# A change to a kernel

A Trainium2 kernel in raw Bass. Each change is traced through the code before it is run; then its result is given, and at the end why.

## The inputs

The reference program's inputs, by name, type and shape:

~~~text
L0_attn_x: float32 [8, 256, 128]
L0_attn_Wqkv: float32 [128, 384]
L0_attn_bqkv: float32 [384]
L0_attn_Wout: float32 [128, 128]
L0_attn_bout: float32 [128]
L0_attn_omega: float32 [2, 16, 8, 32]
L0_attn_quad_nodes: float32 [2]
L0_attn_quad_weights: float32 [2]
L0_ffn_wqkv: float32 [2, 128, 1536]
L0_ffn_q_scale: float32 [2, 64]
L0_ffn_k_scale: float32 [2, 64]
L0_ffn_wo: float32 [2, 512, 128]
L0_ffn_ln_g: float32 [2, 128]
L0_ffn_ln_b: float32 [2, 128]
L0_ffn_w1: float32 [2, 128, 682]
L0_ffn_b1: float32 [2, 682]
L0_ffn_w2: float32 [2, 341, 128]
L0_ffn_b2: float32 [2, 128]
~~~

## The kernel

This version passes the check below. Parts that the changes do not touch are left out, as marked.

~~~python
from contextlib import ExitStack
import concourse.bass as bass
import numpy as np
from concourse import mybir
P = 128
F32 = mybir.dt.float32
BF16 = mybir.dt.bfloat16
ALU = mybir.AluOpType
ACT = mybir.ActivationFunctionType
AXX = mybir.AxisListType.X
BATCH, SEQ, CH = 8, 256, 128
TILES = BATCH * SEQ // P
UPS = SEQ // P
DEPTH = 2
A_HEADS, A_DIM, A_M, A_R = 16, 8, 32, 2
# ... lines 16 to 21 left out
HEADS, DIM, WIN = 8, 64, 64
INNER = HEADS * DIM
HP = HEADS // 2
QK_SCALE = -8.0
KEYS = 2 * WIN
VCOL = DIM + 1
MASKED = 1e30
HID = CH * 4 * 2 // 3
# ... lines 30 to 63 left out
def build(nc, x, Wqkv, bqkv, Wout, bout, omega, nodes, weights, wqkv, q_scale, k_scale, wo, ln_g, ln_b,
          w1, b1, w2, b2, c_rot_cos, c_rot_sin, c_masks, c_ident, c_causal, c_owner, c_node, out):
    with ExitStack() as ctx:
        def sb(name, shape, dt=F32):
            return ctx.enter_context(nc.sbuf_tensor(name, shape, dt))
        def sem(name):
            return ctx.enter_context(nc.semaphore(name))
        x1 = sb("x1", [P, TILES, CH])
        xs = sb("xs", [P, TILES, CH + HALF])
        xc = xs[:, :, 0:CH]
        ident = sb("ident", [P, P])
# ... lines 75 to 78 left out
        rot_cos = sb("rot_cos", [P, UPS, 2, DIM])
        rot_sin = sb("rot_sin", [P, UPS, 2, DIM])
        masks_f = sb("masks_f", [P, 2, 2, KEYS])
        masks = sb("masks", [P, 2, 2, HP, KEYS], BF16)
        a_wqkv = sb("a_wqkv", [P, 3 * CH])
        a_bqkv = sb("a_bqkv", [P, 3 * CH])
        a_wout = sb("a_wout", [P, CH])
        a_bout = sb("a_bout", [P, CH])
# ... lines 87 to 91 left out
        feat_bias = sb("feat_bias", [P, 2])
        feat_ends = sb("feat_ends", [P, 2])
        power = sb("power", [P, 4])
# ... lines 95 to 103 stand in the diff
        zeros = sb("zeros", [P, 512])
        a_none = sb("a_none", [P, 1])
        xn = sb("xn", [P, TILES, CH])
        xnT_all = sb("xnT_all", [P, TILES, P])
        a_qk = sb("a_qk", [P, 2, UPS, 2 * CH])
        a_sq = sb("a_sq", [P, UPS, 2 * CH])
        a_qkn = sb("a_qkn", [P, UPS, 2 * CH])
        a_qkT = sb("a_qkT", [P, 2, 2, SEQ])
        a_exp = sb("a_exp", [P, 2, 4 * SEQ])
        a_f = sb("a_f", [P, 2, 4 * SEQ])
        a_S = sb("a_S", [P, 2, 4, SEQ + P])
        a_vz = sb("a_vz", [P, 3, UPS, A_HEADS, QUAD])
        a_oT = sb("a_oT", [P, 2, GROUPS, SEQ])
# ... lines 117 to 123 stand in the diff
        t_cos = sb("t_cos", [P, DEPTH * UPS, 2, DIM])
        t_sin = sb("t_sin", [P, DEPTH * UPS, 2, DIM])
        hT = sb("hT", [P, 2, SEQ + 1])
        b_sq = sb("b_sq", [P, 2 * INNER])
        b_ss = sb("b_ss", [P, 2 * HEADS])
        b_rn = sb("b_rn", [P, 2 * HEADS])
        b_qk_rot = sb("b_qk_rot", [P, 2 * INNER])
        b_ra = sb("b_ra", [P, 2 * INNER])
        b_rb = sb("b_rb", [P, 2 * INNER])
        b_qT = sb("b_qT", [P, HP, P])
        b_kT = sb("b_kT", [P, HP, 2 * UPS, WIN])
        b_v = sb("b_v", [P, UPS, HEADS, VCOL])
        b_vb = sb("b_vb", [P, UPS, HEADS, VCOL])
        b_mx = sb("b_mx", [P, HEADS])
        b_p = sb("b_p", [P, HEADS, KEYS])
        b_pT = sb("b_pT", [P, HEADS, P])
        b_rs = sb("b_rs", [P, HEADS])
        b_o = sb("b_o", [P, HEADS, DIM])
        b_oT = sb("b_oT", [P, HP, P])
        c_w1 = sb("c_w1", [P, 2, HCH * P])
        c_w2 = sb("c_w2", [P, HCH, CH])
# ... lines 145 to 161 left out
        wide = [ctx.enter_context(nc.psum_tensor(f"wide{i}", [P, 1024], F32)) for i in range(3)]
        bank = [ctx.enter_context(nc.psum_tensor(f"bank{i}", [P, 512], F32)) for i in range(2)]
# ... lines 164 to 171 left out
        attn_w_loaded = sem("attn_w_loaded")
# ... lines 173 to 187 left out
        a_var = [sem("a_var_out"), sem("a_var_in2")]
# ... lines 189 to 204 left out
        feat_exp = sem("feat_exp")
# ... lines 206 to 217 left out
        ay_sb = sem("ay_sb")
# ... lines 219 to 222 left out
        q_rot = sem("q_rot")
# ... lines 224 to 227 left out
        hT_ps = sem("hT_ps")
        hT_sb = sem("hT_sb")
        q_ps = sem("q_ps")
        k_ps = sem("k_ps")
        sqq_sb = sem("sqq_sb")
        sqk_sb = sem("sqk_sb")
# ... lines 234 to 272 left out
        ATTN_LOADS = 2
# ... lines 274 to 278 left out
        PARTS = BATCH
        STEPS_B = TILES
        STEPS_C = BATCH
        block = ctx.enter_context(nc.Block())
        def xt(buf, b, u=0, n=1):
            return buf[:, bass.ds(b * UPS + u, n), :]
        def normed_home(m):
# ... lines 286 to 291 stand in the diff
            return 1 if g else 2
        def flat(t):
            return t.rearrange("p a c -> p (a c)")
        def one(buf, b, u):
            return flat(xt(buf, b, u))
        @block.sync
        def _(sp):
            xv = x.rearrange("b (u p) c -> p (b u) c", p=P)
            def x_load(i, lo, hi):
                sp.dma_start(x1[:, lo:hi, :], xv[:, lo:hi, :]).then_inc(x_loaded[i], 16)
# ... lines 302 to 305 left out
            sp.dma_start(ident[:], c_ident).then_inc(ident_loaded, 16)
# ... lines 307 to 321 left out
            def attn_weights(l):
                if l:
                    sp.wait_ge(wo_ps, l * STEPS_B)
                sp.dma_start(b_wqkv[:], wqkv[l]).then_inc(attn_w_loaded, 16)
                sp.dma_start(b_wo[:], wo[l].rearrange("(k p) n -> p k n", p=P)).then_inc(attn_w_loaded, 16)
            def ffn_weights(l):
# ... lines 328 to 334 left out
                for g in range(2):
                    sp.dma_start(c_w1[:, g, 0:HID], w1[l][:, g * HID:(g + 1) * HID]).then_inc(ffn_w_loaded, 16)
                    for c in range(HCH):
                        n = P if c < HCH - 1 else HLAST
                        at = g * HID + c * P
                        sp.dma_start(c_b1[0:n, g, c:c + 1], b1[l][at:at + n].unsqueeze(1)).then_inc(ffn_w_loaded, 16)
# ... lines 341 to 346 left out
            def values_beside(l, i):
# ... lines 348 to 353 left out
                for here, at in ((slice(0, WIN), u), (slice(WIN, P), 1 - u)):
                    sp.dma_start(b_vb[here, u], b_v[here, at]).then_inc(vb_sb, 16)
            def shifted(l, i):
# ... lines 357 to 361 left out
                sp.dma_start(xs[1:P, i, CH:], xs[0:P - 1, i, HALF:CH]).then_inc(shifted_sb, 16)
                if u:
                    sp.dma_start(xs[0:1, i, CH:], xs[P - 1:P, i - 1, HALF:CH]).then_inc(shifted_sb, 16)
# ... lines 365 to 375 left out
            for f in range(PARTS):
                here = slice(f * TILES // PARTS, (f + 1) * TILES // PARTS)
                sp.wait_ge(f_ready, f + 1)
                sp.dma_start(ov[:, here, :], f_y[:, here, :]).then_inc(out_stored, 16)
            sp.wait_ge(out_stored, PARTS * 16)
        @block.gpsimd
        def _(pool):
# ... lines 383 to 386 left out
            def inverse_root(out, x):
                shape = list(out.shape)
                G.tensor_tensor(x, x, power[:, 2:3].broadcast_to(shape), ALU.add)
                pool.drain()
                return G.tensor_tensor(out, x, power[:, 0:1].broadcast_to(shape), ALU.pow)
            def inverse_norm(out, x):
                G.tensor_tensor(out, x, power[:, 0:1].broadcast_to(list(out.shape)), ALU.pow)
                pool.drain()
# ... lines 395 to 401 stand in the diff
                inverse_norm(a_rn[:, b % 2], a_ss[:, b % 2]).then_inc(a_rn_ready, 1)
            def x_rstds(b):
                here = slice(b * UPS, (b + 1) * UPS)
                pool.wait_ge(x_var, b + 1)
                inverse_root(x_rstd[:, here], x_st2[:, here, 1]).then_inc(x_rstd_ready, 1)
            def tables(l):
                for u in range(UPS):
                    at = l * UPS + u
                    G.tensor_tensor(t_cos[:, at], rot_cos[:, u], qk_scale[:, l], ALU.mult).then_inc(tables_ready, 1)
                    for half in range(2):
                        here = slice(half * DIM // 2, (half + 1) * DIM // 2)
                        there = slice((1 - half) * DIM // 2, (2 - half) * DIM // 2)
                        G.tensor_tensor(t_sin[:, at, :, here], rot_sin[:, u, :, here],
                                        qk_scale[:, l, :, there], ALU.mult).then_inc(tables_ready, 1)
# ... lines 416 to 419 left out
            G.memset(xs[0:1, 0:TILES:UPS, CH:], 0.0).then_inc(edge_zeroed, 1)
            pool.wait_ge(root_in, 1)
            G.tensor_tensor(quad_t[:, 4], quad_t[:, 3], power[:, 1:2].broadcast_to([P, A_R]),
                            ALU.pow).then_inc(root_ready, 1)
# ... lines 424 to 430 stand in the diff
                    x_rstds(g + 3)
                if g + 2 < BATCH:
                    a_head_norms(g + 2)
                if g >= 2:
                    a_rstds(1, g - 2)
# ... lines 436 to 439 left out
            for l in range(DEPTH):
# ... lines 441 to 447 left out
                def b_step(k):
                    if k < TILES:
# ... lines 450 to 459 stand in the diff
                    G.tensor_tensor(xt(xc, b, 0, UPS), xt(xc, b, 0, UPS),
                                    c_b2[:].unsqueeze(1).broadcast_to([P, UPS, CH]), ALU.add).then_inc(xb_ready, 1)
# ... lines 462 to 464 left out
                def f_root(b):
                    here = slice(b * UPS, (b + 1) * UPS)
                    pool.wait_ge(f_var, b + 1)
                    inverse_root(f_rstd[:, here], f_st2[:, here, 1]).then_inc(f_rstd_ready, 1)
                    if b < BATCH - 3:
                        pool.drain()
                        G.tensor_tensor(f_shift[:, here], f_st2[:, here, 0], f_rstd[:, here],
                                        ALU.mult)
                        pool.drain()
                        G.tensor_scalar(f_shift[:, here], f_shift[:, here], -1.0, None,
                                        ALU.mult).then_inc(f_shift_ready, 1)
                def f_added(b):
                    here = slice(b * UPS, (b + 1) * UPS)
# ... lines 478 to 481 left out
                    G.tensor_tensor(f_y[:, here, :], f_y[:, here, :], x1[:, here, :], ALU.add).then_inc(f_ready, 1)
# ... lines 483 to 507 left out
        def _(act):
            def copy(dst, src):
                return nc.scalar.activation(dst, src, ACT.Copy)
# ... lines 511 to 514 left out
            def a_squares(b):
                act.wait_ge(aqk_sb, (b + 1) * UPS)
                act.wait_ge(a_ss_ready, b)
                nc.scalar.activation(a_sq[:], a_qk[:, b % 2], ACT.Square).then_inc(asq_sb, 1)
            def a_qkT_out(b):
                act.wait_ge(aqkT_ps, b + 1)
                copy(a_qkT[:, b % 2], bank[0][:].rearrange("p (a t) -> p a t", a=2)).then_inc(aqkT_sb, 1)
            def a_features_exp(t):
                act.wait_ge(feat_ps, t + 1)
                if t >= 2:
                    act.wait_ge(feat_clip, t - 1)
                nc.scalar.activation(a_exp[:, t % 2], wide[0][:], ACT.Exp, bias=feat_bias[:, 0:1]).then_inc(feat_exp, 1)
            def a_scores_off(t):
                act.wait_ge(aS_ps, t + 1)
                copy(a_S[:, t % 2, :, SEQ:SEQ + P],
                     wide[2][:, 0:512].rearrange("p (i t) -> p i t", t=P)).then_inc(aS_off, 1)
            def a_values_out(b, half):
                act.wait_ge(av_done, 2 * b + half + 1)
                if half == 0 and b >= 2:
                    act.wait_ge(ao_ps, b - 1)
                copy(a_oT[:, b % 2, 2 * half:2 * half + 2],
                     wide[2][:, 512:1024].rearrange("p (g t) -> p g t", t=SEQ)).then_inc(aoT_sb, 1)
            def a_turned_out(b):
                act.wait_ge(ao2_ps, b + 1)
                copy(a_oT2[:], bank[1][:, 0:SEQ]).then_inc(ao2_sb, 1)
            def a_step(g):
                for j in range(4):
# ... lines 542 to 554 left out
                    if j == 3 and 0 < g <= BATCH:
                        a_turned_out(g - 1)
                    if j == 3 and g + 3 < BATCH:
                        x_turned_out(g + 3)
            def x_turned_out(b):
                act.wait_ge(xnT_all_ps, b + 1)
                where = (wide[0][:, 0:SEQ], wide[0][:, 512:512 + SEQ], wide[2][:, 0:SEQ])[b] if b < 3 else bank[0][:, 0:SEQ]
                copy(xt(xnT_all, b, 0, UPS), where.rearrange("p (i t) -> p i t", t=P)).then_inc(xnT_all_sb, 1)
# ... lines 563 to 570 left out
            nc.scalar.activation(feat_ends[:], quad_t[:, 7], ACT.Exp).then_inc(feat_ends_exp, 1)
            a_qkT_out(0)
            a_squares(1)
# ... lines 574 to 598 stand in the diff
                    if m:
                        act.wait_ge(vb_sb, 32 * m)
                    each = bank[0][:].rearrange("p (h d) -> p h d", h=HEADS)
                    copy(b_v[:, i % UPS, :, 0:DIM], each).then_inc(v_sb, 1)
                def b_queries(i):
                    act.wait_ge(qT_ps, l * STEPS_B + i + 1)
                    copy(b_qT[:], wide[2][:, 512:1024].rearrange("p (k t) -> p k t", t=P)).then_inc(qT_sb, 1)
                def b_keys(i):
                    act.wait_ge(kT_ps, l * STEPS_B + i + 1)
                    copy(b_kT[:, :, i % UPS::UPS, :],
                         wide[2][:, 0:512].rearrange("p (k w t) -> p k w t", w=2, t=WIN)).then_inc(kT_sb, 1)
# ... lines 610 to 616 left out
                def b_weights_turned(i, half):
                    act.wait_ge(pT_ps, 2 * (l * STEPS_B + i) + half + 1)
                    where = bank[1][:] if half else wide[0][:, 512:1024]
                    copy(b_pT[:, half * HP:(half + 1) * HP], where.rearrange("p (h t) -> p h t", t=P)).then_inc(pT_sb, 1)
                def b_out_turned(i):
                    act.wait_ge(oT_ps, l * STEPS_B + i + 1)
                    copy(b_oT[:], bank[0][:].rearrange("p (k t) -> p k t", t=P)).then_inc(oT_sb, 1)
                def b_step(k):
                    if k < TILES:
                        b_shifted(k)
                    if 0 <= k - 3 < TILES:
                        b_weights_turned(k - 3, 1)
                    if 0 <= k - 4 < TILES:
                        b_out_turned(k - 4)
                    if k < TILES:
                        b_squares_q(k)
                    if 0 <= k - 2 < TILES:
                        b_exp(k - 2, 0)
                        b_exp(k - 2, 1)
                    if k < TILES:
                        b_squares_k(k)
                    if 0 <= k - 1 < TILES:
                        b_values(k - 1)
                        b_keys(k - 1)
                        b_queries(k - 1)
                    if 0 <= k - 2 < TILES:
                        b_weights_turned(k - 2, 0)
                def c_gelus(m):
# ... lines 645 to 647 left out
                    for c in range(HCH):
                        last = nc.scalar.activation(c_gelu[:, m % 2, c], wide[1][:, c * SEQ:(c + 1) * SEQ], ACT.Gelu,
# ... lines 650 to 655 left out
                def f_scaled(b):
                    act.wait_ge(f_shift_ready, b + 1)
                    for i in range(b * UPS, (b + 1) * UPS):
                        last = nc.scalar.activation(f_y[:, i], xc[:, i], ACT.Identity, bias=f_shift[:, i:i + 1],
# ... lines 660 to 663 left out
                        c_gelus(m + 1)
                    if ahead >= 2:
                        c_affine(m + 2)
# ... lines 667 to 679 stand in the diff
                        nc.scalar.activation(act_none[:], ident[:, 0:1], ACT.Exp)
                i = TILES - 1
                b_weights_turned(i, 1)
# ... lines 683 to 685 left out
                nc.scalar.activation(act_none[:], ident[:, 0:1], ACT.Gelu)
# ... lines 687 to 698 left out
        def _(dve):
            V = nc.vector
            def mult(out, a, b):
                return V.tensor_tensor(out, a, b, ALU.mult)
            def stats(tiles, st6, st2, own=True):
                if own:
                    dve.drain()
                for i, t in enumerate(tiles):
                    V.bn_stats(st6[:, i], t)
                dve.drain()
                for i in range(len(tiles)):
                    last = V.bn_aggr(st2[:, i], st6[:, i])
                return last
            def normalised(out, t, i, st2, rstd):
                return V.tensor_scalar(out, t, st2[:, i, 0:1], rstd[:, i:i + 1], ALU.subtract, ALU.mult)
            def then(ins):
                ins.then_inc(prep_dve, 1)
# ... lines 716 to 719 left out
            def x_stats(b):
                here = slice(b * UPS, (b + 1) * UPS)
                stats(x_tiles[here], x_st6[:, here], x_st2[:, here], own=False).then_inc(x_var, 1)
# ... lines 723 to 730 left out
            V.tensor_scalar(quad_t[:, 0], quad[:, 1], 1.0 / A_M, 2.0 ** -63, ALU.mult, ALU.max).then_inc(quad_logs_in, 1)
            then(V.tensor_scalar(quad_t[:, 2], quad[:, 1], 0.0, None, ALU.is_gt))
            V.tensor_scalar(quad_t[:, 3], quad[:, 0], 0.0, 2.0, ALU.max, ALU.mult).then_inc(root_in, 1)
            def x_normalised(b):
                dve.wait_ge(x_rstd_ready, b + 1)
                for i in range(b * UPS, (b + 1) * UPS):
                    normalised(xn[:, i], x1[:, i], i, x_st2, x_rstd).then_inc(xn_ready, 1)
            def a_biased(b):
                dve.wait_ge(aqkv_ps, b + 1)
                where = [wide[1][:, 0:512], wide[1][:, 512:1024]] if b == 1 else [bank[0][:], bank[1][:]]
                for u in range(UPS):
                    V.tensor_tensor(a_qk[:, b % 2, u], where[u][:, 0:2 * CH], a_bqkv[:, 0:2 * CH],
                                    ALU.add).then_inc(aqk_sb, 1)
                if b >= 3:
                    dve.wait_ge(av_done, 2 * (b - 2))
                for u in range(UPS):
                    V.tensor_tensor(a_vz[:, b % 3, u, :, 0:A_DIM],
                                    where[u][:, 2 * CH:3 * CH].rearrange("p (h d) -> p h d", d=A_DIM),
                                    a_bqkv[:, 2 * CH:3 * CH].rearrange("p (h d) -> p h d", d=A_DIM),
                                    ALU.add).then_inc(av_sb, 1)
            def a_squared_norms(b):
                dve.wait_ge(asq_sb, b + 1)
                V.tensor_reduce(out=a_ss[:, b % 2], in_=a_sq[:].rearrange("p u (h d) -> p (u h) d", d=A_DIM),
                                axis=AXX, op=ALU.add).then_inc(a_ss_ready, 1)
# ... lines 755 to 764 left out
            def a_features_clip(t):
                dve.wait_ge(feat_exp, t + 1)
                V.tensor_scalar(a_f[:, t % 2], a_exp[:, t % 2], feat_ends[:, 0:1], feat_ends[:, 1:2],
                                ALU.max, ALU.min).then_inc(feat_clip, 1)
            def a_scores_diag(t):
                dve.wait_ge(aS_ps, t + 1)
                mult(a_S[:, t % 2, :, 0:SEQ].rearrange("p i (a t) -> p i a t", t=P),
                     wide[1][:].rearrange("p (i a t) -> p i a t", i=4, t=P),
                     causal[:].unsqueeze(1).unsqueeze(1).broadcast_to([P, 4, 2, P])).then_inc(aS_diag, 1)
            def a_outputs(g):
                dve.wait_ge(ao_ps, g + 1)
                o_v = [bank[u][:].rearrange("p (h c) -> p h c", c=QUAD) for u in range(UPS)]
                for u in range(UPS):
                    V.tensor_scalar(a_den[:, 0, u].unsqueeze(2), o_v[u][:, :, A_DIM:A_DIM + 1],
                                    1e-6, None, ALU.max).then_inc(den_ready, 1)
                dve.wait_ge(den_ready, g * 3 + 2)
                V.reciprocal(a_den[:, 1], a_den[:, 0]).then_inc(den_ready, 1)
                dve.wait_ge(den_ready, g * 3 + 3)
                for u in range(UPS):
                    ins = mult(a_o[:, u].rearrange("p (r e d) -> p e r d", r=2, d=A_DIM),
                               o_v[u].rearrange("p (e r) c -> p e r c", r=2)[:, :, :, 0:A_DIM],
                               a_den[:, 1, u].rearrange("p (e r) -> p e r", r=2).unsqueeze(3).broadcast_to(
                                   [P, A_HEADS // 2, 2, A_DIM]))
# ... lines 788 to 808 stand in the diff
                    t = 4 * g + j
                    if j == 0 and 2 <= g < BATCH + 2:
                        a_projected(g - 2)
# ... lines 812 to 821 left out
                    if j == 2 and 2 <= g < BATCH + 2:
                        a_residual(g - 2)
                    if j == 3 and 1 <= g <= BATCH:
                        a_outputs(g - 1)
                    if j == 3 and 3 <= g < BATCH + 3:
                        a_input2(g - 3)
                    if t + 1 < 4 * BATCH:
                        a_features_clip(t + 1)
                    if t < 4 * BATCH:
                        a_scores_diag(t)
            def masks_set():
                V.tensor_copy(masks[:].rearrange("p a b k j -> p (a b) k j"),
                              masks_f[:].rearrange("p a b j -> p (a b) j").unsqueeze(2).broadcast_to([P, 4, HP, KEYS])
                              ).then_inc(masks_ready, 1)
                V.tensor_copy(ident_bf[:], ident[:]).then_inc(masks_ready, 1)
# ... lines 837 to 862 left out
            then(mult(feat_sel[:, 0], quad_t[:, 5], node_sel[:]))
            a_norms_inverted()
            a_normalised(0)
            then(mult(feat_sel[:, 1], quad_t[:, 1], node_sel[:]))
            then(V.tensor_reduce(out=feat_bias[:], in_=feat_sel[:], axis=AXX, op=ALU.add))
            V.tensor_scalar(quad_t[:, 7, 0:1], feat_bias[:, 1:2], -CLIP, None, ALU.add)
            then(V.tensor_scalar(quad_t[:, 7, 1:2], feat_bias[:, 1:2], CLIP, None, ALU.add))
# ... lines 870 to 873 left out
            then(mult(feat_sel[:, 0], quad_t[:, 2], node_sel[:]))
            then(V.tensor_reduce(out=feat_sel[:, 1, 0:1], in_=feat_sel[:, 0], axis=AXX, op=ALU.add))
            x_normalised(2)
            dve.wait_ge(feat_ends_exp, 1)
            then(mult(feat_ends[:], feat_ends[:], feat_sel[:, 1, 0:1].broadcast_to([P, 2])))
            V.tensor_copy(quad_t[:, 5], quad_t[:, 4]).then_inc(prep_done, 1)
            a_squared_norms(1)
            x_stats(3)
# ... lines 882 to 888 stand in the diff
                halves = "p (h b d) -> p h b d"
                def b_cosine(i, a):
                    m, at = l * STEPS_B + i, l * UPS + i % UPS
# ... lines 892 to 905 stand in the diff
                def b_squared_norms(i):
                    m = l * STEPS_B + i
                    dve.wait_ge(sqq_sb, m + 1)
                    dve.wait_ge(sqk_sb, m + 1)
                    V.tensor_reduce(out=b_ss[:], in_=b_sq[:].rearrange(heads, d=DIM),
                                    axis=AXX, op=ALU.add).then_inc(b_ss_ready, 1)
                def b_rotated(i):
                    m = l * STEPS_B + i
                    dve.wait_ge(q_rot, 2 * m + 2)
                    dve.wait_ge(k_rot, 2 * m + 2)
                    V.tensor_tensor(b_ra[:], b_ra[:], b_rb[:], ALU.add).then_inc(rot_sum, 1)
                def b_normalised(i):
# ... lines 918 to 922 left out
                    mult(b_qk_rot[:].rearrange(heads, d=DIM), b_ra[:].rearrange(heads, d=DIM),
                         b_rn[:].unsqueeze(2).broadcast_to([P, 2 * HEADS, DIM])).then_inc(rot_ready, 1)
# ... lines 925 to 934 left out
                def b_sums_inverted(i):
                    dve.wait_ge(o_ps, l * STEPS_B + i + 1)
                    V.reciprocal(rs, o_v[:, :, :, DIM:VCOL]).then_inc(rs_ready, 1)
                def b_weighted(i):
# ... lines 939 to 942 left out
                    mult(b_o[:].rearrange("p (g h) d -> p g h d", g=2), o_v[:, :, :, 0:DIM],
                         rs.broadcast_to([P, 2, HEADS // 2, DIM])).then_inc(o_ready, 1)
                def b_added(i):
                    dve.wait_ge(wo_ps, l * STEPS_B + i + 1)
                    V.tensor_tensor(xc[:, i], xc[:, i], bank[1][:, 0:CH], ALU.add).then_inc(attn_added, 1)
                def b_step(k):
                    if 0 <= k - 1 < TILES:
                        b_cosine(k - 1, 0)
                        b_cosine(k - 1, 1)
                    if 0 <= k - 2 < TILES:
                        b_maximum(k - 2)
                    if 0 <= k - 1 < TILES:
                        b_rotated(k - 1)
                    if 0 <= k - 3 < TILES:
                        b_sums_inverted(k - 3)
                    if 0 <= k - 1 < TILES:
                        b_normalised(k - 1)
                    if 0 <= k - 3 < TILES:
                        b_weighted(k - 3)
                    if 0 <= k - 4 < TILES:
                        b_added(k - 4)
                    if k < TILES:
                        b_squared_norms(k)
                        b_sine(k, 1)
                        b_sine(k, 0)
# ... lines 968 to 985 left out
                def c_gated(m):
                    dve.wait_ge(w1_ps, m + 1)
                    dve.wait_ge(gelu_sb, m + 1)
                    for c in range(HCH):
                        V.scalar_tensor_tensor(out=c_act[:, m % 2, c], in0=wide[0][:, c * SEQ:(c + 1) * SEQ],
                                               scalar=c_b1[:, 0, c:c + 1], in1=c_gelu[:, m % 2, c],
                                               op0=ALU.add, op1=ALU.mult).then_inc(act_ready, 1)
                def c_added(m, b):
                    dve.wait_ge(xb_ready, m + 1)
                    V.tensor_tensor(xt(xc, b, 0, UPS), xt(xc, b, 0, UPS),
                                    product_home(m).rearrange("p (u c) -> p u c", u=UPS),
                                    ALU.add).then_inc(xc_ready, 1)
# ... lines 998 to 1006 left out
                def f_stats(b):
                    here = slice(b * UPS, (b + 1) * UPS)
                    dve.wait_ge(xc_ready, DEPTH * STEPS_C + b + 1)
                    stats([xc[:, i] for i in range(here.start, here.stop)], f_st6[:, here], f_st2[:, here],
                          own=False).then_inc(f_var, 1)
                def f_normalised(b):
                    dve.wait_ge(f_rstd_ready, b + 1)
                    for i in range(b * UPS, (b + 1) * UPS):
                        ins = normalised(f_y[:, i], xc[:, i], i, f_st2, f_rstd)
                    ins.then_inc(f_normed, 1)
                m1 = l * STEPS_C
# ... lines 1018 to 1042 stand in the diff
                        c_stats(m1)
                    if k > TILES:
                        c_normalised(m1 + k - TILES - 1)
# ... lines 1046 to 1059 left out
        def _(pe):
            T = nc.tensor
# ... lines 1062 to 1079 left out
            def a_features(t):
                b, j = t // 4, t % 4
                if j == 0:
                    pe.wait_ge(aqkT_sb, b + 1)
                if t:
                    pe.wait_ge(feat_exp, t)
                for r in range(2):
                    rows, p = slice(r * HALF, (r + 1) * HALF), j + 4 * r
                    last = T.matmul(wide[0][:, r * 512:(r + 1) * 512],
                                    omega_pad[rows, 2 * p:2 * p + 2, :].rearrange("p a f -> p (a f)"),
                                    a_qkT[rows, b % 2].rearrange("p a t -> p (a t)"), start=True, stop=True)
                last.then_inc(feat_ps, 1)
            def a_scores(t):
# ... lines 1093 to 1099 left out
                def block(hh, r, keys, queries):
                    rows = slice(hh * HALF, (hh + 1) * HALF)
                    if keys == queries:
                        at = hh * 512 + r * SEQ + (1 - keys) * P
                        where = wide[1][:, at:at + P]
                    else:
                        at = hh * SEQ + r * P
# ... lines 1107 to 1111 left out
                for n, (first, second) in enumerate(zip(off + diag, diag + off)):
                    ins = block(0, *first)
                    if n == 1:
                        ins.then_inc(aS_upper, 1)
# ... lines 1116 to 1119 left out
            def a_values(t):
                b, j = t // 4, t % 4
                pe.wait_ge(aS_diag, t + 1)
                pe.wait_ge(aS_off, t + 1)
                if j == 0:
                    pe.wait_ge(av_sb, (b + 1) * UPS)
                if j % 2 == 0:
                    pe.wait_ge(aoT_sb, 2 * b + j // 2)
                at = 512 + j % 2 * SEQ
                for keys in range(UPS):
                    for i in range(4):
                        hh, r = i // 2, i % 2
                        weights = a_S[:, t % 2, i, 0:P] if keys else a_S[:, t % 2, i, P:P + SEQ]
                        last = T.matmul(wide[2][i * QUAD:(i + 1) * QUAD, at + keys * P:at + SEQ],
                                        a_vz[:, b % 3, keys, 2 * (j + 4 * r) + hh], weights,
                                        start=keys == 0, stop=keys == UPS - 1)
                if j % 2:
                    last.then_inc(av_done, 1)
            def a_turned_back(b):
                pe.wait_ge(aoT_sb, 2 * b + 2)
                for u in range(UPS):
                    for grp in range(GROUPS):
                        last = T.transpose(bank[u][:, grp * P:(grp + 1) * P], a_oT[:, b % 2, grp, u * P:(u + 1) * P],
                                           ident[:])
                last.then_inc(ao_ps, 1)
            def a_out_turned(b):
                pe.wait_ge(ao_ready, b + 1)
                for u in range(UPS):
                    last = T.transpose(bank[1][:, u * P:(u + 1) * P], a_o[:, u], ident[:])
                last.then_inc(ao2_ps, 1)
            def a_out(b):
                pe.wait_ge(ao2_sb, b + 1)
                for u in range(UPS):
                    last = T.matmul(bank[1][:, u * CH:(u + 1) * CH], a_oT2[:, u * P:(u + 1) * P], a_wout[:],
                                    start=True, stop=True)
                last.then_inc(ay_ps, 1)
            def a_step(g):
                for j in range(4):
# ... lines 1158 to 1166 left out
                    if j == 0 and g + 2 < BATCH:
                        if g >= 2:
                            pe.wait_ge(ay_sb, g - 1)
# ... lines 1170 to 1174 left out
                    if j == 2 and 1 <= g <= BATCH:
                        if g + 1 < BATCH:
                            pe.wait_ge(aqkT_sb, g + 2)
                        if g >= 2:
                            pe.wait_ge(ay_sb, g - 1)
                        a_turned_back(g - 1)
                    if j == 3 and 1 <= g <= BATCH:
                        a_out_turned(g - 1)
                    if j == 3 and g + 3 < BATCH:
                        if g == 0:
                            pe.wait_ge(aqkT_sb, 2)
                        x_turned(g + 3, bank[0])
            def idle_turns(n):
                for _ in range(n):
                    T.matmul(wide[2][:, 512:1024], zeros[:, 0:P], zeros[:], start=True, stop=True)
# ... lines 1190 to 1196 left out
            a_qkv(1)
            idle_turns(3)
            pe.wait_ge(av_sb, UPS)
# ... lines 1200 to 1206 stand in the diff
                    m = l * STEPS_B + i
# ... lines 1208 to 1214 stand in the diff
                                    start=True, stop=True)
# ... lines 1216 to 1228 stand in the diff
                    b_project(i, 2, bank[0][:]).then_inc(v_ps, 1)
                def b_turn(i, a, out):
                    for c in range(HP):
                        at = a * INNER + c * P
                        last = T.transpose(out[:, c * P:(c + 1) * P], b_qk_rot[:, at:at + P], ident[:])
                    return last
                def b_turned(i):
# ... lines 1236 to 1239 left out
                    elif l:
# ... lines 1241 to 1243 left out
                def b_masks(u):
                    kind = 0 if u == 0 else 1
                    for w in range(2):
                        for r in range(2):
                            rows = slice(r * DIM, (r + 1) * DIM)
                            T.matmul(wide[2][w * WIN:(w + 1) * WIN, r * 512:(r + 1) * 512], ident_bf[rows, rows],
                                     masks[rows, kind, w].rearrange("p k j -> p (k j)"), start=True, stop=False)
                def b_scores(i):
# ... lines 1252 to 1255 left out
                    for k in range(HP):
                        for w in range(2):
                            slots = slice(u, u + 2 * UPS - 1, UPS) if w else slice(u, 4 - u, 3 - 2 * u)
                            for r in range(2):
                                rows = slice(r * DIM, (r + 1) * DIM)
                                at = r * 512 + k * KEYS
# ... lines 1262 to 1265 left out
                def b_weights_turned(i, half):
# ... lines 1267 to 1272 left out
                    elif half and l == 0 and i == 0:
                        pe.wait_ge(ay_sb, BATCH)
# ... lines 1275 to 1278 left out
                def b_weighted(i, r):
# ... lines 1280 to 1283 left out
                    for k in range(HP):
                        h = 2 * k + r
                        at = h // 4 * 512 + h % 4 * VCOL
# ... lines 1287 to 1307 left out
                def b_step(k):
                    if k < TILES:
                        b_input_turned(k)
                    if 0 <= k - 2 < TILES:
                        b_scores(k - 2)
                    if k < TILES:
                        b_queries(k)
                    if 0 <= k - 3 < TILES:
                        b_weighted(k - 3, 0)
                        b_weighted(k - 3, 1)
                    if 0 <= k - 4 < TILES:
                        b_out(k - 4)
                    if k < TILES:
                        b_keys(k)
                    if 0 <= k - 1 < TILES:
                        b_values(k - 1)
                        b_turned(k - 1)
                    if 0 <= k - 2 < TILES:
                        b_weights_turned(k - 2, 0)
                    if 0 <= k - 3 < TILES:
                        b_out_turn(k - 3)
                    if 0 <= k - 2 < TILES:
                        b_weights_turned(k - 2, 1)
# ... lines 1331 to 1340 left out
                def c_out(m):
                    pe.wait_ge(act_ready, (m + 1) * HCH)
                    pe.wait_ge(xc_ready, STEPS_C + m - m % STEPS_C + max(m % STEPS_C - 1, 0))
                    for u in range(UPS):
                        for c in range(HCH):
                            last = T.matmul(product_home(m)[:, u * CH:(u + 1) * CH],
# ... lines 1347 to 1357 left out
                        pe.wait_ge(act_ready, (m + 1) * HCH)
                        c_hidden(m + 1, 0)
                    c_out(m)
# ... lines 1361 to 1380 stand in the diff
                    pe.wait_ge(attn_w_loaded, (l + 1) * (ATTN_LOADS * 16))
                for k in range(0 if l else 2, TILES + 2):
                    b_step(k)
# ... lines 1384 to 1415 left out
~~~

## The check

Each version is built for the chip and then run in the instruction-level simulator with its race detector on. The run must end, and the outputs must be finite and agree with the reference within bounds. A version can fail by a data race, a semaphore race, a deadlock, NaN or inf, wrong values, a read of memory that it has not written, or a refusal by the build. The simulator fills memory that was never written with NaN and refuses most reads of bytes that still belong to an earlier tile. The race detector takes semaphore waits and drains, with what follows from them, as order. Queue order serves between TensorE's matmuls and transposes, except in the row-tile case below; on another engine it does not order a compute instruction's write after an earlier compute instruction's read, whatever the distance. It also counts as data races, when nothing orders them, two engines on one PSUM bank and 32-partition quadrant, reads included; two matmuls from different row tiles of one tiling mode into one bank and quadrant; and two Pool instructions in which different Q7 cores both read or both write the same 16 partitions, the cores being counted from each operand's start partition. A wait on an engine's compute instruction covers its earlier compute instructions. Most reads of SBUF or PSUM bytes last written under another tensor's name are refused, padding included.

## Change 1, to the kernel above

~~~diff
--- before.py
+++ after.py
@@ -95,9 +95,9 @@
         x_st6 = sb("x_st6", [P, TILES, 6])
         x_st2 = sb("x_st2", [P, TILES, 2])
         x_rstd = sb("x_rstd", [P, TILES])
-        st6 = sb("st6", [P, 3, UPS, 6])
-        st2 = sb("st2", [P, 3, UPS, 2])
-        rstd = sb("rstd", [P, 3, UPS])
+        st6 = sb("st6", [P, 4, UPS, 6])
+        st2 = sb("st2", [P, 4, UPS, 2])
+        rstd = sb("rstd", [P, 4, UPS])
         a_ss = sb("a_ss", [P, 2, UPS * 2 * A_HEADS])
         a_rn = sb("a_rn", [P, 2, UPS * 2 * A_HEADS])
         a_root = sb("a_root", [P, 4, UPS * 2 * A_HEADS])
@@ -117,7 +117,7 @@
         a_den = sb("a_den", [P, 2, UPS, A_HEADS])
         a_o = sb("a_o", [P, UPS, CH])
         a_oT2 = sb("a_oT2", [P, SEQ])
-        a_y = sb("a_y", [P, UPS, CH])
+        a_y = sb("a_y", [P, 2, UPS, CH])
         b_wqkv = sb("b_wqkv", [P, 3 * INNER])
         b_wo = sb("b_wo", [P, HP, CH])
         qk_scale = sb("qk_scale", [P, DEPTH, 2, DIM])
@@ -286,6 +286,11 @@
             return (wide[1][:, 3 * SEQ:4 * SEQ], wide[2][:, 0:SEQ])[m % STEPS_C] if m % STEPS_C < 2 else bank[0][:, 0:SEQ]
         def product_home(m):
             return wide[2][:, 3 * SEQ:4 * SEQ] if m % 2 else wide[2][:, 0:SEQ]
+        def hT_home(l, i):
+            return wide[1][:, 0:P] if l == 0 and i == 1 else wide[0][:, 0:P]
+        def qk_home(l, i, a):
+            home = wide[0] if l == 0 and i == 0 else wide[1]
+            return home[:, a * INNER:(a + 1) * INNER]
         def halves_of(i):
             return xs[:, i].rearrange("p (a c) -> p a c", c=HALF)[:, 0:3:2]
         def turn_at(g):
@@ -395,7 +400,7 @@
                 return G.tensor_scalar(out, out, 1e12, None, ALU.min)
             def a_rstds(i, g):
                 pool.wait_ge(a_var[i], g + 1)
-                at = i * (1 + g % 2)
+                at = 2 * i + g % 2
                 inverse_root(rstd[:, at], st2[:, at, :, 1]).then_inc(a_rstd[i], 1)
             def a_head_norms(b):
                 pool.wait_ge(a_ss_ready, b + 1)
@@ -424,7 +429,7 @@
             for b in range(1, FRONT):
                 x_rstds(b)
             a_head_norms(1)
-            for g in range(BATCH + 1):
+            for g in range(BATCH):
                 if g >= 2:
                     a_rstds(0, g - 2)
                 if FRONT <= g + 3 < BATCH:
@@ -450,10 +455,13 @@
                         head_norms(k)
                 if l == 0:
                     b_step(0)
+                    a_rstds(0, BATCH - 2)
+                    b_step(1)
                     a_rstds(0, BATCH - 1)
-                    a_rstds(1, BATCH - 1)
-                for k in range(0 if l else 1, TILES):
+                for k in range(0 if l else 2, TILES):
                     b_step(k)
+                    if l == 0 and k in (3, 5):
+                        a_rstds(1, BATCH - 2 + (k == 5))
                 def biased(m):
                     b = m % STEPS_C
                     pool.wait_ge(fhn_ready, (m + 1) * UPS)
@@ -574,25 +582,24 @@
             x_turned_out(2)
             act.wait_ge(prep_done, 1)
             a_features_exp(0)
-            for g in range(BATCH):
+            for g in range(BATCH - 1):
                 a_step(g)
             for l in range(DEPTH):
                 def b_shifted(i):
                     b, u = i // UPS % 2, i % UPS
                     act.wait_ge(hT_ps, l * STEPS_B + i + 1)
                     at = u * P
-                    copy(hT[0:64, b, at:at + P], wide[0][0:64, 0:P]).then_inc(hT_sb, 1)
-                    copy(hT[64:P, b, at + 1:at + 1 + P], wide[0][64:P, 0:P]).then_inc(hT_sb, 1)
+                    copy(hT[0:64, b, at:at + P], hT_home(l, i)[0:64]).then_inc(hT_sb, 1)
+                    copy(hT[64:P, b, at + 1:at + 1 + P], hT_home(l, i)[64:P]).then_inc(hT_sb, 1)
                 def b_squares_q(i):
                     m = l * STEPS_B + i
                     act.wait_ge(q_ps, m + 1)
                     if m:
                         act.wait_ge(b_ss_ready, m)
-                    nc.scalar.activation(b_sq[:, 0:INNER], wide[1][:, 0:INNER], ACT.Square).then_inc(sqq_sb, 1)
+                    nc.scalar.activation(b_sq[:, 0:INNER], qk_home(l, i, 0), ACT.Square).then_inc(sqq_sb, 1)
                 def b_squares_k(i):
                     act.wait_ge(k_ps, l * STEPS_B + i + 1)
-                    nc.scalar.activation(b_sq[:, INNER:2 * INNER], wide[1][:, INNER:2 * INNER],
-                                         ACT.Square).then_inc(sqk_sb, 1)
+                    nc.scalar.activation(b_sq[:, INNER:2 * INNER], qk_home(l, i, 1), ACT.Square).then_inc(sqk_sb, 1)
                 def b_values(i):
                     m = l * STEPS_B + i
                     act.wait_ge(v_ps, m + 1)
@@ -667,13 +674,29 @@
                 m1 = l * STEPS_C
                 if l == 0:
                     last = BATCH - 1
-                    a_values_out(last, 1)
+                    t = 4 * last
+                    a_features_exp(t + 1)
+                    a_values_out(last - 1, 1)
+                    a_scores_off(t)
+                    a_features_exp(t + 2)
+                    a_scores_off(t + 1)
+                    a_features_exp(t + 3)
+                    a_values_out(last, 0)
                     act.wait_ge(zeroed, B_SET)
                     b_shifted(0)
+                    a_scores_off(t + 2)
                     b_squares_q(0)
+                    a_scores_off(t + 3)
+                    a_turned_out(last - 1)
                     b_squares_k(0)
+                    a_values_out(last, 1)
+                    b_shifted(1)
+                    b_squares_q(1)
+                    b_squares_k(1)
                     a_turned_out(last)
-                    b_step(1)
+                    b_values(0)
+                    b_keys(0)
+                    b_queries(0)
                 for k in range(0 if l else 2, TILES + 2):
                     b_step(k)
                     if l and k == 0:
@@ -788,21 +811,23 @@
                 ins.then_inc(ao_ready, 1)
             def a_projected(g):
                 dve.wait_ge(ay_ps, g + 1)
-                V.tensor_tensor(a_y[:], bank[1][:, 0:SEQ].rearrange("p (u c) -> p u c", u=UPS),
+                y = a_y[:, g % 2]
+                V.tensor_tensor(y, bank[1][:, 0:SEQ].rearrange("p (u c) -> p u c", u=UPS),
                                 a_bout[:].unsqueeze(1).broadcast_to([P, UPS, CH]), ALU.add).then_inc(ay_sb, 1)
-                stats([a_y[:, u] for u in range(UPS)], st6[:, 0], st2[:, 0]).then_inc(a_var[0], 1)
+                stats([y[:, u] for u in range(UPS)], st6[:, g % 2], st2[:, g % 2]).then_inc(a_var[0], 1)
             def a_residual(g):
                 dve.wait_ge(a_rstd[0], g + 1)
+                y = a_y[:, g % 2]
                 for u in range(UPS):
-                    normalised(a_y[:, u], a_y[:, u], u, st2[:, 0], rstd[:, 0])
+                    normalised(y[:, u], y[:, u], u, st2[:, g % 2], rstd[:, g % 2])
                 dve.drain()
-                V.tensor_tensor(xt(x1, g, 0, UPS), xt(x1, g, 0, UPS), a_y[:], ALU.add)
-                at = 1 + g % 2
+                V.tensor_tensor(xt(x1, g, 0, UPS), xt(x1, g, 0, UPS), y, ALU.add)
+                at = 2 + g % 2
                 stats([one(x1, g, u) for u in range(UPS)], st6[:, at], st2[:, at]).then_inc(a_var[1], 1)
             def a_input2(g):
                 dve.wait_ge(a_rstd[1], g + 1)
                 for u in range(UPS):
-                    ins = normalised(one(xc, g, u), one(x1, g, u), u, st2[:, 1 + g % 2], rstd[:, 1 + g % 2])
+                    ins = normalised(one(xc, g, u), one(x1, g, u), u, st2[:, 2 + g % 2], rstd[:, 2 + g % 2])
                 ins.then_inc(xc_ready, 1)
             def a_step(g):
                 for j in range(4):
@@ -882,7 +907,7 @@
             dve.wait_ge(x_loaded[3], 16)
             dve.wait_ge(const_loaded, CONST_LOADS * 16)
             a_features_clip(0)
-            for g in range(BATCH):
+            for g in range(BATCH - 1):
                 a_step(g)
             for l in range(DEPTH):
                 heads = "p (h d) -> p h d"
@@ -892,14 +917,14 @@
                     if a == 0 and m:
                         dve.wait_ge(rot_ready, m)
                     here = slice(a * INNER, (a + 1) * INNER)
-                    mult(b_ra[:, here].rearrange(heads, d=DIM), wide[1][:, here].rearrange(heads, d=DIM),
+                    mult(b_ra[:, here].rearrange(heads, d=DIM), qk_home(l, i, a).rearrange(heads, d=DIM),
                          t_cos[:, at, a].unsqueeze(1).broadcast_to([P, HEADS, DIM])).then_inc(k_rot if a else q_rot, 1)
                 def b_sine(i, a):
                     m, at = l * STEPS_B + i, l * UPS + i % UPS
                     if a and m:
                         dve.wait_ge(rot_sum, m)
                     here = slice(a * INNER, (a + 1) * INNER)
-                    swapped = wide[1][:, here].rearrange(halves, h=HEADS, b=2)[:, :, ::-1, :]
+                    swapped = qk_home(l, i, a).rearrange(halves, h=HEADS, b=2)[:, :, ::-1, :]
                     mult(b_rb[:, here].rearrange(halves, h=HEADS, b=2), swapped,
                          t_sin[:, at, a].rearrange("p (b d) -> p b d", b=2).unsqueeze(1).broadcast_to(
                              [P, HEADS, 2, DIM // 2])).then_inc(k_rot if a else q_rot, 1)
@@ -1018,25 +1043,39 @@
                 dve.wait_ge(tables_ready, (l + 1) * TABLE_OPS)
                 if l == 0:
                     last = BATCH - 1
+                    t = 4 * last
+                    a_projected(last - 2)
+                    a_features_clip(t + 1)
+                    a_scores_diag(t)
+                    a_features_clip(t + 2)
+                    masks_set()
+                    a_scores_diag(t + 1)
+                    a_residual(last - 2)
+                    a_features_clip(t + 3)
+                    a_scores_diag(t + 2)
+                    a_outputs(last - 1)
+                    b_sine(0, 0)
+                    b_cosine(0, 0)
+                    a_input2(last - 3)
+                    a_scores_diag(t + 3)
+                    b_sine(0, 1)
+                    b_cosine(0, 1)
+                    b_squared_norms(0)
                     a_projected(last - 1)
-                    a_residual(last - 1)
+                    b_rotated(0)
                     a_outputs(last)
-                    b_step(0)
-                    a_projected(last)
-                    masks_set()
-                    a_input2(last - 2)
-                    b_cosine(0, 0)
-                    b_cosine(0, 1)
-                    b_rotated(0)
-                    a_input2(last - 1)
                     b_normalised(0)
-                    a_residual(last)
                     b_squared_norms(1)
                     b_sine(1, 1)
                     b_sine(1, 0)
-                    a_input2(last)
+                    a_projected(last)
                 for k in range(0 if l else 2, TILES + 3):
                     b_step(k)
+                    if l == 0 and 2 <= k <= 7:
+                        if k in (3, 5):
+                            a_residual(last - 1 + (k == 5))
+                        elif k != 6:
+                            a_input2({2: last - 2, 4: last - 1, 7: last}[k])
                     if k == TILES:
                         if l == 0:
                             dve.wait_ge(edge_zeroed, 1)
@@ -1200,7 +1239,7 @@
             a_qk_turned(0)
             a_features(0)
             x_turned(2, wide[2][:, 0:512])
-            for g in range(BATCH):
+            for g in range(BATCH - 1):
                 a_step(g)
             for l in range(DEPTH):
                 def b_input_turned(i):
@@ -1208,7 +1247,11 @@
                     pe.wait_ge(xc_ready, l * STEPS_C + i // UPS + 1)
                     if i >= 4:
                         pe.wait_ge(o_ready, m - 3)
-                    T.transpose(wide[0][:, 0:P], xc[:, i], ident[:]).then_inc(hT_ps, 1)
+                    elif l == 0 and i == 0:
+                        pe.wait_ge(feat_exp, 4 * BATCH)
+                    elif l == 0 and i == 2:
+                        pe.wait_ge(q_rot, 2)
+                    T.transpose(hT_home(l, i), xc[:, i], ident[:]).then_inc(hT_ps, 1)
                 def b_project(i, a, out):
                     at = i % UPS * P
                     return T.matmul(out, hT[:, i // UPS % 2, at:at + P], b_wqkv[:, a * INNER:(a + 1) * INNER],
@@ -1216,13 +1259,13 @@
                 def b_queries(i):
                     m = l * STEPS_B + i
                     pe.wait_ge(hT_sb, 2 * m + 2)
-                    if i:
+                    if l + i > 1:
                         pe.wait_ge(q_rot, 2 * m)
-                    b_project(i, 0, wide[1][:, 0:INNER]).then_inc(q_ps, 1)
+                    b_project(i, 0, qk_home(l, i, 0)).then_inc(q_ps, 1)
                 def b_keys(i):
-                    if i:
+                    if l + i > 1:
                         pe.wait_ge(k_rot, 2 * (l * STEPS_B + i))
-                    b_project(i, 1, wide[1][:, INNER:2 * INNER]).then_inc(k_ps, 1)
+                    b_project(i, 1, qk_home(l, i, 1)).then_inc(k_ps, 1)
                 def b_values(i):
                     if 0 < i < 3:
                         pe.wait_ge(v_sb, l * STEPS_B + i)
@@ -1361,20 +1404,36 @@
                 m1 = l * STEPS_C
                 if l == 0:
                     last = BATCH - 1
-                    a_values(4 * BATCH - 1)
+                    t = 4 * last
+                    a_features(t + 1)
+                    a_values(t - 1)
+                    a_out(last - 2)
+                    a_scores(t)
+                    a_features(t + 2)
+                    a_values(t)
+                    a_scores(t + 1)
+                    a_features(t + 3)
+                    a_values(t + 1)
+                    b_input_turned(0)
+                    a_scores(t + 2)
+                    pe.wait_ge(ay_sb, last - 1)
+                    a_turned_back(last - 1)
+                    pe.wait_ge(attn_w_loaded, ATTN_LOADS * 16)
+                    b_queries(0)
+                    a_values(t + 2)
+                    a_scores(t + 3)
+                    a_out_turned(last - 1)
+                    b_keys(0)
+                    a_values(t + 3)
                     a_out(last - 1)
-                    b_input_turned(0)
+                    b_input_turned(1)
                     pe.wait_ge(ay_sb, last)
                     a_turned_back(last)
-                    pe.wait_ge(attn_w_loaded, ATTN_LOADS * 16)
-                    b_queries(0)
-                    b_keys(0)
-                    a_out_turned(last)
-                    b_input_turned(1)
-                    a_out(last)
                     b_queries(1)
                     b_keys(1)
+                    a_out_turned(last)
                     b_values(0)
+                    a_out(last)
                     b_turned(0)
                     pe.wait_ge(masks_ready, 2)
                 else:
~~~

### Trace

1. The diff, hunk by hunk:
 - `st6`, `st2`, `rstd` grow from 3 slots to 4, and `a_y` gains a parity index.
 - `hT_home` puts step (0,1) in `wide[1][:, 0:P]`. `qk_home` puts step (0,0) in `wide[0]` and all others in `wide[1]`.
 - Pool: `a_rstds` indexes `2 * i + g % 2`. The front loop runs g = 0..7, and the last rstds move between the `b_step`s.
 - ACT: the loop loses g = 7, `b_shifted` and both squares use the homes, and the tail is unrolled by hand.
 - DVE: `a_projected`, `a_residual`, `a_input2` use parity slots. `b_cosine` and `b_sine` read `qk_home`. The tail is reordered, and residual and input2 work moves to k = 2..7.
 - PE: the loop loses g = 7. `b_input_turned` gains waits on `feat_exp` and `q_rot`, the queries and keys guards become `l + i > 1`, and the tail is unrolled.

2. Slots. `a_projected(g)` writes `st2[:, g % 2]`. Pool `a_rstds(0, g)` uses `at = g % 2`, and i = 1 uses 2 + g % 2. `a_residual(7)` uses 1 and then 3; `a_input2(7)` uses 3. All are below 4. SBUF growth is about 1 KiB for `a_y` plus under 200 bytes; the total cannot be formed from the printed lines.

3. Pool order against DVE. The front loop ends with `a_rstds(0, 5)` and `a_rstds(1, 5)` at g = 7. The DVE tail runs `a_projected(5)`, whose `a_var[0]` reaches 6, then `a_residual(5)`, whose `a_var[1]` reaches 6. Pool `b_step(0)` then needs `b_ss_ready` 1, which DVE gives in `b_squared_norms(0)` before `a_projected(6)`. Pool `b_step(1)` needs the second norms, issued before `a_projected(7)`. `a_residual(6)` comes after DVE step 3 and Pool `a_rstds(1, 6)` after Pool step 3. `a_residual(7)` and `a_rstds(1, 7)` both follow step 5. `a_input2(6)` at k = 4 and `a_input2(7)` at k = 7 come after their producers. No cycle appears here.

4. PE into `wide[0]`. `b_input_turned(0)` waits `feat_exp` ≥ 32. That is every Exp that reads `wide[0]`, t = 0..31, so both banks of `wide[0]` are free. `b_queries(0)` waits `hT_sb` ≥ 2, after both copies have read `wide[0][:, 0:P]`. The write side closes.

5. PE into `wide[1]`. `b_input_turned(1)` follows `a_values(t + 3)`, with t + 3 = 31, which waits `aS_diag` ≥ 32. The DVE reads of `wide[1]` are therefore over. `b_queries(1)` waits `hT_sb` ≥ 4, so the transpose has been copied out. The guard `l + i > 1` drops the `q_rot` wait for i = 1, but nothing of step 0 lives in `wide[1]`. This closes.

6. The DVE readers of the new home. What orders `b_sine(0, 0)` after the matmul that fills `wide[0][:, 0:512]`? The body of `b_sine` is printed whole. Its only wait is `if a and m: dve.wait_ge(rot_sum, m)`, and with a = 0, m = 0 it does not run. `b_cosine(0, 0)` has `if a == 0 and m: dve.wait_ge(rot_ready, m)`, also skipped at m = 0. Neither names `q_ps` or `k_ps`.
 In the old order `b_step(0)` placed `b_squared_norms(0)` before the sines. That function waits `sqq_sb` ≥ 1 and `sqk_sb` ≥ 1. ACT's squares wait `q_ps` and `k_ps`, so these waits covered both the PE writes and ACT's own reads.

7. The new order is `a_scores_diag(t + 2)`, `a_outputs(last - 1)`, `b_sine(0, 0)`, `b_cosine(0, 0)`, `a_input2(last - 3)`, `a_scores_diag(t + 3)`, `b_sine(0, 1)`, `b_cosine(0, 1)`, `b_squared_norms(0)`. Could an earlier DVE wait cover `b_queries(0)`?
 - `a_scores_diag(t + 2)` waits `aS_ps` ≥ 31, given by `a_scores(t + 2)`, which is before `b_queries(0)` on PE.
 - `a_outputs(6)` waits `ao_ps` ≥ 7, incremented by the last transpose of `a_turned_back(6)`. PE then has a wait on `attn_w_loaded` and only then `b_queries(0)`. The other waits in `a_outputs` are on `den_ready`, DVE's own.
 - `a_residual(5)` waits on Pool's `a_rstd[0]`, and Pool there depends on DVE statistics, not on the queries.
 So no wait reaches the increment of `q_ps`. PE writes `wide[0][:, 0:512]` while DVE may read it. Both sides are released at about the same point, and the mult can read the old feature products.

8. Could ACT supply the order? `b_squares_q(0)` waits `q_ps` ≥ 1 and reads the same bank of `wide[0]`, but DVE waits for `sqq_sb` only in `b_squared_norms(0)`, four mults later. Even if the matmul had finished, ACT's Square and DVE's sine read one bank on the same quadrants with nothing between them. The Trainium skill's PSUM page says ScalarE and VectorE reads of one bank and quadrant at once raise `PSUM_COLLISION`, reads against reads included.

9. The key half. `a_scores_diag(t + 3)` waits `aS_ps` ≥ 32 from `a_scores(t + 3)`, which PE issues after `b_queries(0)` but before `b_keys(0)`. So `b_sine(0, 1)` on `wide[0][:, 512:1024]` is equally unordered with the key matmul and with `b_squares_k(0)`.

10. Is there a stop before this point? DVE up to `a_outputs(6)` needs scores 28..30 and `a_turned_back(6)`. ACT's `a_values_out(last, 0)` follows Exp 31, and PE's `a_values(t + 1)` is issued before `b_input_turned(0)`, so PE proceeds. `a_out_turned(6)` needs `ao_ready` 7, given by `a_outputs(6)` ahead of the sines. ACT's `a_turned_out(6)` then gets `ao2_ps`, and `b_squares_k(0)` follows `b_keys(0)`. `b_squared_norms(0)` is reached, and no cycle is seen.

11. Step 1 of layer 0 is sound: `b_squared_norms(1)` precedes `b_sine(1, 1)` and `b_sine(1, 0)`, and covers ACT's squares too.

12. Ranking. The unordered reads of `wide[0]` by `b_sine(0, 0)` and `b_cosine(0, 0)`, against PE's `b_queries(0)` and ACT's Square, hold on every schedule, because no semaphore links them. Stale products would also give wrong values, but the race detector should report the access first. A data race is forecast.

Verdict before the run: it fails with a data race (chance of passing: 4 in 100).

### Result

The version failed with a data race.

~~~text
PsumBankConflict: PSUM bank conflict (core 0): DVE READ(wide0) and the earlier PE WRITE(wide0) both use PSUM bank 0, partitions 0-31, and nothing orders them: the earlier instruction is PE instruction #828 and engine DVE is only synchronized with PE instructions through #827.
Prior Instruction I-5202 :  PE Matmult wait:S[hT_sb]>=2 out=[dt.float32@wide0_set:[[1024, 128], [1, 512]]] in=[dt.float32@b_wqkv_set:[[1536, 128], [1, 512]], dt.float32@hT_set:[[514, 128], [1, 128]]] start_tensor_calc=True stop_tensor_calc=True tile_size=(128, 128) tile_position=(0, 0)  update:S[q_ps]++1
Current Instruction I-2779 : DVE TensorTensor out=[dt.float32@b_rb_set:[[1024, 128], [1, 512]]] in=[dt.float32@wide0_set+32:[[1024, 128], [64, 8], [-32, 2], [1, 32]], dt.float32@t_sin_set:[[512, 128], [0, 8], [1, 64]]] op=AluOpType.mult  update:S[q_rot]++1
~~~

## Trying a fix

Steps 6 to 9 found it: PE #828, the `b_queries(0)` matmul updating `q_ps`, writes `wide0`; DVE, synchronized through #827, reads it in `b_sine(0, 0)`. Waiting there on `sqq_sb` or `sqk_sb` orders matmul and Square for both halves and keeps the new DVE order.

~~~diff
--- before.py
+++ after.py
@@ -922,4 +922,5 @@
                 def b_sine(i, a):
                     m, at = l * STEPS_B + i, l * UPS + i % UPS
+                    dve.wait_ge(sqk_sb if a else sqq_sb, m + 1)
                     if a and m:
                         dve.wait_ge(rot_sum, m)
~~~

Each sine is the first DVE reader of its half, so the cosine behind it is covered too. Later steps already waited through `b_squared_norms`. The key wait needs `a_out_turned(6)`, whose `ao_ready` comes from the earlier `a_outputs(6)`, so no cycle is seen. The query wait also places ACT's Square before `q_rot` 2, on which `b_input_turned(2)` relies. The remaining risk is a second fault in the hand-ordered tail, partly behind left-out waits. Chance of passing: 84 in 100.

The patched version passed the check.

The pass confirms that the one wait line orders both halves and that no deadlock or further fault stops the check; it was not run on a chip. It cures the fault and keeps DVE's new order, giving up only the overlap of the step-0 mults with ACT's Squares. In all other steps `b_squared_norms` already gave this order, so waits before the tail's two step-0 `b_sine` calls would also do. Neither half was run alone.

## Why change 1 failed

The rule comes from the check: two engines on one PSUM bank and quadrant need an order, reads included. Before the change, `b_step(0)` ran `b_squared_norms(0)` ahead of the sines, and its waits on `sqq_sb` and `sqk_sb` stood for PE's writes and for ACT's reads.

A chip would be harmed whenever the accesses overlap: the Trainium skill's PSUM page gives `PSUM_COLLISION`, status 1004 and wrong read data for a TensorE write against a VectorE read. Without overlap the mult can still read old data (not run).

The trace in hindsight. Steps 6 and 7 decided it, and they hold: no wait inside `b_sine` runs at m = 0, and none before it reaches `q_ps`.

Step 3 rests partly on the left-out body of Pool's `head_norms`, and step 10 on left-out lines of `a_scores`. The patched version's pass leaves no deadlock or space refusal there.

ACT's Square beside DVE's sine (step 8) and the key half (step 9) are ordered in the patched version by the same line. The message names only the query pair, so no run showed these two alone.

To carry over. When a change moves PSUM readers that do not themselves wait for the writer, find which earlier call on that engine carried the wait on the writer and on the other reading engine, and check that it still comes first for each bank.
